# Start-up credits, zero-count waits and the completion counter of the last sweep in a seven-sweep graph kernel

A Trainium2 kernel in raw Bass, reviewed for correctness before it was run.

## The reference

~~~python
import numpy as np
import jax
import jax.numpy as jnp
def _softmax(x, axis=-1):
    return jax.nn.softmax(x, axis=axis)
def _gelu(x):
    return jax.nn.gelu(x, approximate=True)
def _silu(x):
    return jax.nn.silu(x)
def _sigmoid(x):
    return jax.nn.sigmoid(x)
def _layernorm(x, axis=-1, eps=1e-5):
    m = jnp.mean(x, axis=axis, keepdims=True)
    v = jnp.var(x, axis=axis, keepdims=True)
    return (x - m) / jnp.sqrt(v + eps)
def _scatter_add(tgt, idx, src, axis=0):
    return tgt.at[idx].add(src)
def _segment_sum(src, seg, n):
    return jax.ops.segment_sum(src, seg, n)
kernel_name = 'mk_adj_preln_d4_adj_64_ae8ba7'
def setup_inputs(seed: int = 0):
    np.random.seed(seed)
    _w = jnp.asarray
    def _rec_inputs():
        import jax
        import jax.numpy as jnp
        _gk = jax.random.key(seed)
        x = -0.000929 + 1 * jax.random.normal(jax.random.fold_in(_gk, 1), (8192, 64), jnp.float32)
        _a = jax.random.bernoulli(jax.random.fold_in(_gk, 2), 0.00195312, (8192, 8192))
        _a = jnp.logical_or(_a, jnp.eye(8192, dtype=bool))
        _af = _a.astype(jnp.float32)
        _af = _af * jax.random.uniform(jax.random.fold_in(_gk, 3), (8192, 8192), jnp.float32, 0.05, 1)
        adj = _af
        return x, adj
    x, adj = _rec_inputs()
    def _L0_gnn_setup():
        import jax, jax.numpy as jnp
        import numpy as np
        HOP = 2
        N = 16384
        HIDDEN = 64
        key = jax.random.key(seed)
        k1, k2, k3 = jax.random.split(key, 3)
        user_embs = jax.random.normal(k1, (N, HIDDEN), dtype=jnp.float32)
        adj = jax.random.uniform(k2, (N, N), dtype=jnp.float32)
        limit = float(np.sqrt(6.0 / (2 * HIDDEN + HIDDEN)))
        W = jax.random.uniform(k3, (HOP, 2 * HIDDEN, HIDDEN), dtype=jnp.float32, minval=-limit, maxval=limit)
        return {'user_embs': user_embs, 'adj': adj, 'W': W}
    _L0_gnn_all = _L0_gnn_setup()
    _L0_gnn_in = {k: v for k, v in _L0_gnn_all.items() if k in ('W', )}
    del _L0_gnn_all
    def _L1_gnn_setup():
        import jax, jax.numpy as jnp
        import numpy as np
        N = 10000
        DIM = 64
        F_CONST = 1.0
        B_CONST = 0.1
        R_CONST = 0.01
        key = jax.random.key(seed)
        k1, k2 = jax.random.split(key)
        t = jnp.zeros((1,), dtype=jnp.float32)
        x = jax.random.uniform(k1, (N, DIM), dtype=jnp.float32)
        A = jax.random.uniform(k2, (N, N), dtype=jnp.float32)
        return {'t': t, 'x': x, 'A': A}
    _L1_gnn_all = _L1_gnn_setup()
    _L1_gnn_in = {k: v for k, v in _L1_gnn_all.items() if k in ('t', )}
    del _L1_gnn_all
    def _L2_gnn_setup():
        import jax, jax.numpy as jnp
        import numpy as np
        N = 8192
        DIN = 64
        DH = 64
        DOUT = 64
        SPARSITY = 0.01
        key = jax.random.key(seed)
        ks = jax.random.split(key, 9)
        x = jax.random.normal(ks[0], (N, DIN), dtype=jnp.float32)
        A = (jax.random.uniform(ks[1], (N, N)) < SPARSITY).astype(jnp.float32)
        left_weights = jax.random.normal(ks[2], (N, N), dtype=jnp.float32)
        def lin(k, fan_in, fan_out):
            k1, k2 = jax.random.split(k)
            bound = 1.0 / np.sqrt(fan_in)
            W = jax.random.uniform(k1, (fan_out, fan_in), minval=-bound, maxval=bound, dtype=jnp.float32)
            b = jax.random.uniform(k2, (fan_out,), minval=-bound, maxval=bound, dtype=jnp.float32)
            return (W, b)
        W0, b0 = lin(ks[3], DIN, DH)
        W1, b1 = lin(ks[4], DH, DH)
        W2, b2 = lin(ks[5], DH, DOUT)
        return {'x': x, 'A': A, 'left_weights': left_weights, 'W0': W0, 'b0': b0, 'W1': W1, 'b1': b1, 'W2': W2, 'b2': b2}
    _L2_gnn_all = _L2_gnn_setup()
    _L2_gnn_in = {k: v for k, v in _L2_gnn_all.items() if k in ('W0', 'b0', 'W1', 'b1', 'W2', 'b2', )}
    del _L2_gnn_all
    def _L3_gnn_setup():
        import jax, jax.numpy as jnp
        import numpy as np
        N = 16384
        IN_C = 64
        OUT_C = 64
        key = jax.random.key(seed)
        k1, k2, k3 = jax.random.split(key, 3)
        g_data = jax.random.normal(k1, (N, IN_C), dtype=jnp.float32)
        g_adj = jax.random.uniform(k2, (N, N), dtype=jnp.float32)
        bound = 1.44 * np.sqrt(6.0 / (IN_C + OUT_C))
        W = jax.random.uniform(k3, (IN_C, OUT_C), dtype=jnp.float32, minval=-bound, maxval=bound)
        return {'g_data': g_data, 'g_adj': g_adj, 'W': W}
    _L3_gnn_all = _L3_gnn_setup()
    _L3_gnn_in = {k: v for k, v in _L3_gnn_all.items() if k in ('W', )}
    del _L3_gnn_all
    return {
        "x": x,
        "adj": adj,
        "L0_gnn_W": _L0_gnn_in["W"],
        "L1_gnn_t": _L1_gnn_in["t"],
        "L2_gnn_W0": _L2_gnn_in["W0"],
        "L2_gnn_b0": _L2_gnn_in["b0"],
        "L2_gnn_W1": _L2_gnn_in["W1"],
        "L2_gnn_b1": _L2_gnn_in["b1"],
        "L2_gnn_W2": _L2_gnn_in["W2"],
        "L2_gnn_b2": _L2_gnn_in["b2"],
        "L3_gnn_W": _L3_gnn_in["W"],
    }
def reference(x, adj, L0_gnn_W, L1_gnn_t, L2_gnn_W0, L2_gnn_b0, L2_gnn_W1, L2_gnn_b1, L2_gnn_W2, L2_gnn_b2, L3_gnn_W):
    import jax
    import jax.numpy as jnp
    def _L0_gnn_ref(user_embs, adj, W):
        import jax, jax.numpy as jnp
        import numpy as np
        HOP = 2
        N = 16384
        HIDDEN = 64
        x = user_embs
        for k in range(HOP):
            agg = adj @ x
            x = jnp.tanh(jnp.concatenate([agg, x], axis=1) @ W[k])
        return x
    def _L1_gnn_ref(t, x, A):
        import jax, jax.numpy as jnp
        import numpy as np
        N = 10000
        DIM = 64
        F_CONST = 1.0
        B_CONST = 0.1
        R_CONST = 0.01
        Ax = A @ x
        outer = R_CONST * jnp.sum(x * Ax, axis=1, keepdims=True)
        return F_CONST - B_CONST * x - outer
    def _L2_gnn_ref(x, A, left_weights, W0, b0, W1, b1, W2, b2):
        import jax, jax.numpy as jnp
        import numpy as np
        N = 8192
        DIN = 64
        DH = 64
        DOUT = 64
        SPARSITY = 0.01
        w = left_weights * A
        for W, b in ((W0, b0), (W1, b1), (W2, b2)):
            x = w @ x
            x = x @ W.T + b
        return x
    def _L3_gnn_ref(g_data, g_adj, W):
        import jax, jax.numpy as jnp
        import numpy as np
        N = 16384
        IN_C = 64
        OUT_C = 64
        n = g_adj.shape[0]
        a = g_adj + jnp.eye(n, dtype=g_adj.dtype)
        deg = a.sum(axis=1)
        dinv = jnp.where(deg > 0, deg ** (-0.5), 0.0)
        a_norm = dinv[:, None] * a * dinv[None, :]
        out = a_norm @ g_data
        out = out @ W
        return out
    h = jnp.maximum(_layernorm(x, axis=-1), 0.0)
    x = x + _L0_gnn_ref(h, adj, L0_gnn_W)
    h = jnp.maximum(_layernorm(x, axis=-1), 0.0)
    x = x + _L1_gnn_ref(L1_gnn_t, h, adj)
    h = jnp.maximum(_layernorm(x, axis=-1), 0.0)
    x = x + _L2_gnn_ref(h, adj, adj, L2_gnn_W0, L2_gnn_b0, L2_gnn_W1, L2_gnn_b1, L2_gnn_W2, L2_gnn_b2)
    h = jnp.maximum(_layernorm(x, axis=-1), 0.0)
    x = x + _L3_gnn_ref(h, adj, L3_gnn_W)
    return x
_drawn_inputs = setup_inputs
def setup_inputs(seed=0):
    import zlib
    import numpy as np
    out = dict(_drawn_inputs(seed))
    spreads = {}
    factors = {'L2_gnn_b1': 4.743, 'L2_gnn_b2': 8.0}
    for name, (base, spread) in spreads.items():
        noise = np.random.default_rng([zlib.crc32(name.encode()), seed]).standard_normal(out[name].shape)
        drawn = base * np.exp(spread * noise) if base else spread * noise
        out[name] = jnp.asarray(drawn.astype(out[name].dtype))
    for name, factor in factors.items():
        out[name] = (out[name] * factor).astype(out[name].dtype)
    return out
~~~

## The kernel before

This version passed the check below.

~~~python
from contextlib import ExitStack
import concourse.bass as bass
from concourse import mybir
F32 = mybir.dt.float32
I32 = mybir.dt.int32
ALU = mybir.AluOpType
ACT = mybir.ActivationFunctionType
AX = mybir.AxisListType.X
P = 128
D = 64
SW = 1024
NT = SW // P
NQ = 4
BANK = 512
NI = SW // BANK
SWEEPS = 7
EPS = 1e-5
F_CONST, B_CONST, R_CONST = 1.0, 0.1, 0.01
TINY = 1.1754944e-38
RSQRT_GUESS = float(0x5F3759DF)
TURNED = (1, 2, 7)
BY_SQUARE = (4, 5, 6)
def graph_layers(nc, x, adj, wstack, wcat, bias, eye, out):
    NTILES = x.shape[1]
    T = NTILES // NT
    assert adj.shape[0] == T * T * NQ and T >= 2
    TRI = T * (T - 1) // 2
    FIRST_USED = [0] + list(range(T - 1, 0, -1))
    def strip_of(k, s):
        return s if k % 2 else (T - 1) - s
    def tri_index(k, s, u):
        return T * (T - 1) + (k - 2) * TRI + s * (s - 1) // 2 + u
    def stage_index(k, s):
        return T * s if k == 1 else T * T + (k - 2) * (TRI + T) + s * (s + 1) // 2
    def first_shared(k, s):
        return (T - 1) * s + T if k == 1 else stage_index(k, s) + 1
    def square_index(k, s):
        if k == 3:
            return s * (s - 1) // 2
        return TRI + (k - 4) * (TRI + T) + s * (s + 1) // 2
    def strips_before(k, s):
        return T * (k - 1) + s
    def over_strips(eng, k, strip):
        strip(k, 0)
        if k == 1 and T > 2:
            with eng.Fori(1, T - 1) as s:
                strip(k, s)
            strip(k, T - 1)
        else:
            with eng.Fori(1, T) as s:
                strip(k, s)
    def is_first(s):
        return isinstance(s, int) and s == 0
    def is_last(s):
        return isinstance(s, int) and s == T - 1
    with ExitStack() as ctx:
        def sb(name, shape, dt=F32):
            return ctx.enter_context(nc.sbuf_tensor(name, shape, dt))
        def ps(name, shape):
            return ctx.enter_context(nc.psum_tensor(name, shape, F32))
        def sem(name):
            return ctx.enter_context(nc.semaphore(name))
        diag = sb("diag", [P, NQ, 2, SW])
        tri = sb("tri", [P, NQ, 2, SW])
        sq = sb("sq", [P, NQ, 2, SW])
        row_sums = sq[:, 0]
        result = sq[:, :, :, :].rearrange("p q b i -> p (q b i)")[:, 0:T * NT * D].rearrange(
            "p (t d) -> p t d", d=D)
        vecs = sb("vecs", [P, NTILES, 2, D])
        resid = sb("resid", [P, NTILES, D])
        partial = sb("partial", [P, NTILES * P])
        stage = sb("stage", [P, 2, NT // 2, 2, D])
        alone_sb = sb("alone_sb", [P, SW])
        shared_sb = sb("shared_sb", [P, SW])
        new_x = sb("new_x", [P, NT, D])
        cen = sb("cen", [P, NT, D])
        cen2 = sb("cen2", [P, NT, D])
        small = sb("small", [P, 6, NT])
        degree = sb("degree", [P, NTILES])
        dinv = sb("dinv", [P, NTILES])
        dtmp = sb("dtmp", [P, 4, NTILES])
        w_top = sb("w_top", [P, SWEEPS, D])
        w_cat = sb("w_cat", [P, 2, D])
        bias_sb = sb("bias_sb", [P, 3, D])
        ident = sb("ident", [P, P])
        zeros = sb("zeros", [P, P], mybir.dt.bfloat16)
        ones = sb("ones", [P, 2])
        alone_ps = ps("alone_ps", [P, NI, BANK])
        shared_ps = ps("shared_ps", [P, NI, BANK])
        turn_ps = ps("turn_ps", [P, NI, BANK])
        post_ps = ps("post_ps", [P, BANK])
        deg_ps = ps("deg_ps", [P, BANK])
        x_loaded = [sem("x_loaded_first"), sem("x_loaded_rest")]
        w_loaded = sem("w_loaded")
        consts_set = sem("consts_set")
        diag_landed = [sem(f"diag_landed{q}") for q in range(NQ)]
        tri_landed = [sem(f"tri_landed{q}") for q in range(NQ)]
        diag_used = [sem(f"diag_used{q}") for q in range(NQ)]
        tri_used = [sem(f"tri_used{q}") for q in range(NQ)]
        sq_ready = [sem(f"sq_ready{q}") for q in range(NQ)]
        sq_free = [sem(f"sq_free{q}") for q in range(NQ)]
        stage_ready = [sem(f"stage_ready{j}") for j in range(2)]
        stage_free = [sem(f"stage_free{j}") for j in range(2)]
        vec_ready = sem("vec_ready")
        rows_added = sem("rows_added")
        deg_done = sem("deg_done")
        deg_copied = sem("deg_copied")
        alone_done = sem("alone_done")
        alone_copied = sem("alone_copied")
        shared_done = sem("shared_done")
        shared_copied = sem("shared_copied")
        partial_kept = sem("partial_kept")
        turned = sem("turned")
        turn_copied = sem("turn_copied")
        post_done = sem("post_done")
        tanh_ready = sem("tanh_ready")
        resid_kept = sem("resid_kept")
        step = sem("step")
        out_ready = sem("out_ready")
        out_stored = sem("out_stored")
        turns_before = {1: 0, 2: T, 7: 2 * T}
        def computed(eng, *values):
            for v in values:
                if isinstance(v, bass.AP):
                    (eng.lower_ap_dma if v.tensor.name == adj.tensor.name else eng.lower_ap)(v)
                elif not isinstance(v, int):
                    eng.compute_val(v)
        def apart(eng):
            eng.wait_ge(consts_set, 1)
        block = ctx.enter_context(nc.Block())
        @block.sync
        def _(sp):
            for n, c in enumerate(FIRST_USED):
                sp.dma_start(resid[:, c * NT:(c + 1) * NT, :],
                             x[:, c * NT:(c + 1) * NT, :]).then_inc(x_loaded[min(n, 1)], 16)
            def load_d(k, s):
                i = strip_of(k, s)
                first = i * (T + 1) * NQ
                for q in range(NQ):
                    computed(sp, adj[first + q], strips_before(k, s),
                             NQ * T * (s - 1) + q + 1 if k == 1 else 0)
                    if not (k == 1 and is_first(s)):
                        sp.wait_ge(diag_used[q], strips_before(k, s))
                        if k == 1:
                            sp.wait_ge(rows_added, NQ * T * (s - 1) + q + 1)
                    sp.dma_start(diag[:, q].rearrange("p b i -> p (b i)"), adj[first + q]).then_inc(
                        diag_landed[q], 16)
            def load_t(k, i, j, n, added):
                first = (i * T + j) * NQ
                for q in range(NQ):
                    computed(sp, adj[first + q], n)
                    if added is not None:
                        sp.wait_ge(rows_added, added + q + 1)
                    sp.wait_ge(tri_used[q], n)
                    sp.dma_start(tri[:, q].rearrange("p b i -> p (b i)"), adj[first + q]).then_inc(
                        tri_landed[q], 16)
            def strip(k, s):
                i = strip_of(k, s)
                if k == 1 or not is_first(s):
                    load_d(k, s)
                if k == 1:
                    if not is_last(s):
                        with sp.Fori(0, T - 1 - s) as a:
                            load_t(k, i, (T - 1) - a, (T - 1) * s + a, NQ * (T * s + a))
                    if not is_first(s):
                        with sp.Fori(0, s) as j:
                            load_t(k, i, j, (T - 2) * s + (T - 1) + j,
                                   NQ * ((T - 1) * s + (T - 1) + j))
                elif not is_first(s):
                    with sp.Fori(0, s) as u:
                        load_t(k, i, strip_of(k, u), tri_index(k, s, u), None)
            for k in range(1, SWEEPS + 1):
                if k == 2:
                    sp.wait_ge(rows_added, NQ * T * T)
                over_strips(sp, k, strip)
        @block.gpsimd
        def _(pool):
            nc.gpsimd.memset(zeros[:, :], 0.0)
            nc.gpsimd.memset(ones[:, :], 1.0).then_inc(consts_set, 1)
            pool.dma_start(ident[:, :], eye).then_inc(w_loaded, 16)
            for h in range(2):
                pool.dma_start(w_top[h * D:(h + 1) * D], wstack.rearrange("k a b -> a k b")).then_inc(
                    w_loaded, 16)
            pool.dma_start(w_cat[:, :, :], wcat.rearrange("k a b -> a k b")).then_inc(w_loaded, 16)
            pool.dma_start(bias_sb[:, :, :], bias).then_inc(w_loaded, 16)
            def put(j, n, half, strips=None):
                for h in range(2):
                    tiles = bass.ds(j * NT + h * (NT // 2), NT // 2)
                    computed(pool, n, *([] if strips is None else [strips]), vecs[:, tiles, 0 if half is None else half, :])
                    apart(pool)
                    pool.wait_ge(stage_free[h], n)
                    if strips is not None and h == 0:
                        pool.wait_ge(vec_ready, strips)
                    if half is None:
                        nc.gpsimd.tensor_copy(stage[:, h], vecs[:, tiles, :, :]).then_inc(
                            stage_ready[h], 1)
                    else:
                        nc.gpsimd.tensor_copy(stage[:, h, :, half, :],
                                              vecs[:, tiles, half, :]).then_inc(stage_ready[h], 1)
            def strip(k, s):
                f = (k - 1) % 2
                n = stage_index(k, s)
                if k == 1 and is_first(s):
                    pool.wait_ge(vec_ready, 1)
                elif is_first(s):
                    pool.wait_ge(vec_ready, T * k)
                put(strip_of(k, s), n, f)
                if k == 1 and not is_last(s):
                    with pool.Fori(0, T - 1 - s) as a:
                        put((T - 1) - a, n + 1 + a, f, strips=a + 2)
                if not is_first(s):
                    with pool.Fori(0, s) as u:
                        number = first_shared(k, s) + u
                        if k < SWEEPS:
                            put(strip_of(k, u), number, None, strips=T * k + u + 1)
                        else:
                            put(strip_of(k, u), number, f)
            for k in range(1, SWEEPS + 1):
                over_strips(pool, k, strip)
        @block.scalar
        def _(act):
            def square(q, src, landed, landings, m, squared):
                act.wait_ge(landed[q], landings)
                act.wait_ge(sq_free[q], m)
                nc.scalar.activation(sq[:, q], src[:, q], ACT.Square).then_inc(squared[q], 1)
            def post(k, s):
                i = strip_of(k, s)
                act.wait_ge(post_done, strips_before(k, s) + 1)
                z = post_ps[:, :].rearrange("p (t d) -> p t d", d=D)
                if k == 1:
                    nc.scalar.activation(vecs[:, bass.ds(i * NT, NT), 1, :], z,
                                         ACT.Tanh).then_inc(vec_ready, 1)
                else:
                    act.wait_ge(resid_kept, s)
                    nc.scalar.activation(new_x[:, :, :], z, ACT.Tanh).then_inc(tanh_ready, 1)
            def copy_turned(k, s):
                other = D * (k % 2)
                act.wait_ge(turned, turns_before[k] + s + 1)
                act.wait_ge(post_done, strips_before(k, s))
                nc.scalar.activation(shared_sb[other:other + D, :],
                                     turn_ps[other:other + D].rearrange("p b i -> p (b i)"),
                                     ACT.Copy).then_inc(turn_copied, 1)
            def strip(k, s):
                if k in TURNED:
                    if k < SWEEPS and not is_first(s):
                        post(k, s - 1)
                    copy_turned(k, s)
                if k in BY_SQUARE:
                    m = square_index(k, s)
                    for q in range(NQ):
                        square(q, diag, diag_landed, 16 * ((T - 1) * (k - 1) + s + 1), m, diag_used)
                if 3 <= k <= 6 and not is_first(s):
                    with act.Fori(0, s) as u:
                        m = square_index(k, s) + (0 if k == 3 else 1) + u
                        for q in range(NQ):
                            square(q, tri, tri_landed, 16 * (tri_index(k, s, u) + 1), m,
                                   tri_used if k in (4, 5) else sq_ready)
                if k == SWEEPS and not is_first(s):
                    store(s - 1)
            def store(s):
                act.wait_ge(out_ready, s + 1)
                tiles = bass.ds(strip_of(SWEEPS, s) * NT, NT)
                act.dma_start(out[:, tiles, :], result[:, tiles, :]).then_inc(out_stored, 16)
            for k in range(1, SWEEPS + 1):
                if k == 3:
                    act.wait_ge(deg_done, T)
                over_strips(act, k, strip)
                if k < 3:
                    post(k, T - 1)
            store(T - 1)
            act.wait_ge(out_stored, 16 * T)
        @block.tensor
        def _(pe):
            def add_zero(bank, cols, **flags):
                return nc.tensor.matmul(bank[0:cols, 0:1], zeros[:, 0:cols], zeros[:, 0:1],
                                        skip_group_check=True, **flags)
            def alone(k, src, n, begins, ready, value, freed, turn):
                f = (k - 1) % 2
                other = D * (1 - f)
                for q in range(NQ):
                    h = q // 2
                    if q % 2 == 0:
                        pe.wait_ge(stage_ready[h], n + 1)
                    pe.wait_ge(ready[q], value)
                    for i in range(NI):
                        for b in range(2):
                            last = nc.tensor.matmul(
                                alone_ps[b * D:(b + 1) * D, i, :], stage[:, h, 2 * (q % 2) + b, f, :],
                                src[:, q, b, i * BANK:(i + 1) * BANK],
                                start=begins and q == 0, stop=False, skip_group_check=True)
                            if q == 2 and i == 0 and b == 0:
                                last.then_inc(stage_free[0], 1)
                    last.then_inc(freed[q], 1)
                    if q % 2 == 1 and turn:
                        for t in range(NT // 2):
                            last = nc.tensor.matmul(
                                turn_ps[other:other + D, h, t * P:(t + 1) * P],
                                stage[:, h, t, f, :], ident[:, :], start=True, stop=True)
                        if h == 1:
                            last.then_inc(turned, 1)
                add_zero(alone_ps[:, 0], D, start=False, stop=False).then_inc(stage_free[1], 1)
            def shared(k, n, n_tri, m):
                for q in range(NQ):
                    h = q // 2
                    if q % 2 == 0:
                        pe.wait_ge(stage_ready[h], n + 1)
                    if k in (1, 2, 3, 6):
                        pe.wait_ge(tri_landed[q], 16 * (n_tri + 1))
                    if k in (3, 6):
                        pe.wait_ge(sq_ready[q], m + 1)
                    if k in (4, 5):
                        pe.wait_ge(tri_used[q], n_tri + 1)
                    for b in range(2):
                        both = stage[:, h, 2 * (q % 2) + b].rearrange("p g d -> p (g d)")
                        for i in range(NI):
                            cols = slice(i * BANK, (i + 1) * BANK)
                            ends = b == 1 and i == NI - 1
                            if k in (3, 6):
                                of_a, of_w = [nc.tensor.matmul(
                                    shared_ps[g * D:(g + 1) * D, i, :], both[:, g * D:(g + 1) * D],
                                    src[:, q, b, cols], start=False, stop=False,
                                    skip_group_check=True) for g, src in enumerate((tri, sq))]
                                first = of_a
                                if ends:
                                    of_a.then_inc(tri_used[q], 1)
                                    of_w.then_inc(sq_free[q], 1)
                            else:
                                src, used = (tri, tri_used) if k < 3 else (sq, sq_free)
                                first = nc.tensor.matmul(shared_ps[:, i, :], both,
                                                         src[:, q, b, cols], start=False,
                                                         stop=False, skip_group_check=True)
                                if ends:
                                    first.then_inc(used[q], 1)
                            if q == 2 and b == 0 and i == 0:
                                first.then_inc(stage_free[0], 1)
                add_zero(shared_ps[:, 0], P, start=False, stop=False).then_inc(stage_free[1], 1)
            def bounds(bank, opens):
                for i in range(NI):
                    last = add_zero(bank[:, i], P, start=opens, stop=not opens)
                return last
            def post(k, s):
                f = (k - 1) % 2
                before = strips_before(k, s)
                pe.wait_ge(alone_copied, before + 1)
                pe.wait_ge(shared_copied, before + 1)
                if k in TURNED:
                    pe.wait_ge(turn_copied, turns_before[k] + s + 1)
                if k < SWEEPS:
                    pe.wait_ge(vec_ready, T + before)
                else:
                    pe.wait_ge(vec_ready, SWEEPS * T)
                    pe.wait_ge(out_ready, s)
                rows = slice(0, P) if k in TURNED else slice(f * D, (f + 1) * D)
                w_shared = w_cat[:, k - 1, :] if k < 3 else w_top[rows, k - 1, :]
                for t in range(NT):
                    nc.tensor.matmul(post_ps[:, t * D:(t + 1) * D], alone_sb[:, t * P:(t + 1) * P],
                                     w_top[:, k - 1, :], start=True, stop=False)
                    last = nc.tensor.matmul(post_ps[:, t * D:(t + 1) * D],
                                            shared_sb[rows, t * P:(t + 1) * P], w_shared,
                                            start=False, stop=True)
                last.then_inc(post_done, 1)
            def sum_degrees(s):
                pe.wait_ge(rows_added, NQ * T * (s + 1))
                pe.wait_ge(deg_copied, s)
                for t in range(NT):
                    for b in range(2):
                        last = nc.tensor.matmul(deg_ps[:, t:t + 1], row_sums[:, b, t * P:(t + 1) * P],
                                                ones[:, 0:1], start=b == 0, stop=b == 1)
                last.then_inc(deg_done, 1)
            def strip(k, s):
                n = stage_index(k, s)
                if k == 1 and not is_first(s):
                    sum_degrees(s - 1)
                pe.wait_ge(alone_copied, strips_before(k, s))
                if k in TURNED:
                    pe.wait_ge(turn_copied, turns_before[k] + s)
                if k in BY_SQUARE:
                    alone(k, sq, n, True, diag_used, strips_before(k, s) + 1, sq_free, False)
                else:
                    alone(k, diag, n, True, diag_landed, 16 * ((T - 1) * (k - 1) + s + 1), diag_used,
                          k in TURNED)
                if k == 2 and is_first(s):
                    sum_degrees(T - 1)
                if k == 1 and not is_last(s):
                    with pe.Fori(0, T - 1 - s) as a:
                        alone(k, tri, n + 1 + a, False, tri_landed, 16 * ((T - 1) * s + a + 1),
                              tri_used, False)
                if k < SWEEPS:
                    bounds(alone_ps, False).then_inc(alone_done, 1)
                if not is_first(s):
                    post(k, s - 1)
                    if k < SWEEPS:
                        pe.wait_ge(partial_kept, strips_before(k, s))
                        bounds(shared_ps, True)
                        with pe.Fori(0, s) as u:
                            if k == 1:
                                shared(k, first_shared(k, s) + u, (T - 2) * s + (T - 1) + u, None)
                            else:
                                m = (0 if k == 3 else TRI) + s * (s - 1) // 2 + u
                                shared(k, n + 1 + u, tri_index(k, s, u), m)
                        bounds(shared_ps, False).then_inc(shared_done, 1)
                    else:
                        with pe.Fori(0, s) as u:
                            alone(k, tri, n + 1 + u, False, tri_landed,
                                  16 * (tri_index(k, s, u) + 1), tri_used, False)
                if k == SWEEPS:
                    bounds(alone_ps, False).then_inc(alone_done, 1)
            pe.wait_ge(consts_set, 1)
            pe.wait_ge(w_loaded, 16 * 5)
            for k in range(1, SWEEPS + 1):
                over_strips(pe, k, strip)
                post(k, T - 1)
        @block.vector
        def _(dve):
            class Steps:
                def __init__(self, base):
                    self.base, self.n = base, 0
                def then(self, ins):
                    self.n += 1
                    ins.then_inc(step, 1)
                    dve.wait_ge(step, self.base + self.n)
            def spread(col, n=NT):
                return col.rearrange("p (t o) -> p t o", o=1).broadcast_to([P, n, D])
            def rsqrt(steps, y, v, t):
                steps.then(nc.vector.tensor_scalar(y.bitcast(I32), v.bitcast(I32), -0.5, RSQRT_GUESS,
                                                   ALU.mult, ALU.add))
                for _ in range(3):
                    steps.then(nc.vector.tensor_tensor(t, y, y, ALU.mult))
                    steps.then(nc.vector.scalar_tensor_tensor(out=t, in0=t, scalar=-0.5, in1=v,
                                                              op0=ALU.mult, op1=ALU.mult))
                    steps.then(nc.vector.scalar_tensor_tensor(out=y, in0=t, scalar=1.5, in1=y,
                                                              op0=ALU.add, op1=ALU.mult))
            def norm(steps, src, dst, scale=None):
                total, mean, var, t, y = (small[:, c, :] for c in range(5))
                steps.then(nc.vector.reduce_sum(total, src, AX))
                steps.then(nc.vector.tensor_scalar(mean, total, 1.0 / D, None, ALU.mult))
                steps.then(nc.vector.tensor_tensor(cen[:, :, :], src, spread(mean), ALU.subtract))
                steps.then(nc.vector.tensor_tensor(cen2[:, :, :], cen[:, :, :], cen[:, :, :],
                                                   ALU.mult))
                steps.then(nc.vector.reduce_sum(total, cen2[:, :, :], AX))
                steps.then(nc.vector.tensor_scalar(var, total, 1.0 / D, EPS, ALU.mult, ALU.add))
                rsqrt(steps, y, var, t)
                if scale is not None:
                    steps.then(nc.vector.tensor_tensor(y, y, scale, ALU.mult))
                nc.vector.scalar_tensor_tensor(out=dst, in0=cen[:, :, :], scalar=0.0, in1=spread(y),
                                               op0=ALU.max, op1=ALU.mult).then_inc(vec_ready, 1)
            def keep(x_i):
                nc.vector.tensor_copy(x_i, new_x[:, :, :]).then_inc(resid_kept, 1)
            KEPT_BEFORE = {2: 0, 3: T, 6: 2 * T, 7: 3 * T}
            POST_STEPS = {1: 0, 2: 17, 3: 21, 4: 0, 5: 0, 6: 19, 7: 1}
            steps_used = [0]
            def post(k, s):
                i = strip_of(k, s)
                tiles = bass.ds(i * NT, NT)
                z = post_ps[:, :].rearrange("p (t d) -> p t d", d=D)
                x_i = resid[:, tiles, :]
                v_next = vecs[:, tiles, k % 2, :]
                steps = Steps(steps_used[0] + POST_STEPS[k] * s)
                computed(dve, x_i, v_next, vecs[:, tiles, 0, :], dinv[:, tiles], result[:, tiles, :])
                if k == 2:
                    dve.wait_ge(tanh_ready, s + 1)
                else:
                    dve.wait_ge(post_done, strips_before(k, s) + 1)
                if k < SWEEPS:
                    dve.wait_ge(vec_ready, strips_before(k + 1, s))
                else:
                    dve.wait_ge(vec_ready, SWEEPS * T)
                    dve.wait_ge(out_ready, s)
                if k in KEPT_BEFORE:
                    dve.wait_ge(resid_kept, KEPT_BEFORE[k] + (s if k < SWEEPS else 0))
                if k == 2:
                    steps.then(nc.vector.tensor_tensor(new_x[:, :, :], new_x[:, :, :], x_i, ALU.add))
                    norm(steps, new_x[:, :, :], v_next)
                    keep(x_i)
                elif k == 3:
                    h = vecs[:, tiles, 0, :]
                    dot = small[:, 5, :]
                    mul = nc.vector.tensor_tensor(cen[:, :, :], z, h, ALU.mult)
                    steps.then(mul)
                    steps.then(nc.vector.reduce_sum(dot, cen[:, :, :], AX))
                    steps.then(nc.vector.tensor_scalar(dot, dot, -R_CONST, F_CONST, ALU.mult,
                                                       ALU.add))
                    steps.then(nc.vector.scalar_tensor_tensor(out=cen2[:, :, :], in0=h,
                                                              scalar=-B_CONST, in1=spread(dot),
                                                              op0=ALU.mult, op1=ALU.add))
                    steps.then(nc.vector.tensor_tensor(new_x[:, :, :], x_i, cen2[:, :, :], ALU.add))
                    norm(steps, new_x[:, :, :], v_next)
                    keep(x_i)
                elif k in (4, 5):
                    b = bias_sb[:, k - 4:k - 3, :].broadcast_to([P, NT, D])
                    add = nc.vector.tensor_tensor(v_next, z, b, ALU.add)
                    add.then_inc(vec_ready, 1)
                elif k == 6:
                    b = bias_sb[:, 2:3, :].broadcast_to([P, NT, D])
                    add = nc.vector.tensor_tensor(cen[:, :, :], z, b, ALU.add)
                    steps.then(add)
                    steps.then(nc.vector.tensor_tensor(new_x[:, :, :], x_i, cen[:, :, :], ALU.add))
                    norm(steps, new_x[:, :, :], v_next, scale=dinv[:, tiles])
                    keep(x_i)
                elif k == 7:
                    mul = nc.vector.tensor_tensor(cen[:, :, :], z, spread(dinv[:, tiles]), ALU.mult)
                    steps.then(mul)
                    done = nc.vector.tensor_tensor(result[:, tiles, :], x_i, cen[:, :, :], ALU.add)
                    done.then_inc(out_ready, 1)
                assert k == 1 or steps.n == POST_STEPS[k], (k, steps.n)
            def copy_alone(k, s):
                dve.wait_ge(alone_done, strips_before(k, s) + 1)
                dve.wait_ge(post_done, strips_before(k, s))
                nc.vector.tensor_copy(alone_sb[:, :], alone_ps[:, :, :].rearrange(
                    "p b i -> p (b i)")).then_inc(alone_copied, 1)
            def copy_shared(k, s):
                i = strip_of(k, s)
                fin = slice(D * ((k - 1) % 2), D * ((k - 1) % 2) + D)
                beg = slice(D * (k % 2), D * (k % 2) + D)
                cols = bass.ds(i * SW, SW)
                banks = shared_ps[:, :, :].rearrange("p b i -> p (b i)")
                computed(dve, partial[fin, cols], partial[beg, cols])
                if is_first(s) or k == SWEEPS:
                    if k > 1:
                        apart(dve)
                    dve.wait_ge(post_done, strips_before(k, s))
                    if k == 1:
                        nc.vector.memset(shared_sb[fin, :], 0.0).then_inc(shared_copied, 1)
                    else:
                        nc.vector.tensor_copy(shared_sb[fin, :], partial[fin, cols]).then_inc(
                            shared_copied, 1)
                    if k < SWEEPS:
                        nc.vector.memset(partial[beg, cols], 0.0).then_inc(partial_kept, 1)
                    return
                dve.wait_ge(shared_done, (T - 1) * (k - 1) + s)
                if k == 1:
                    nc.vector.tensor_copy(shared_sb[fin, :], banks[fin]).then_inc(shared_copied, 1)
                else:
                    nc.vector.tensor_tensor(shared_sb[fin, :], banks[fin], partial[fin, cols],
                                            ALU.add).then_inc(shared_copied, 1)
                nc.vector.tensor_copy(partial[beg, cols], banks[beg]).then_inc(partial_kept, 1)
            def add_rows(src, landed, landings, n, begins=False):
                for q in range(NQ):
                    dve.wait_ge(landed[q], landings)
                    if begins and q == 0:
                        nc.vector.tensor_copy(row_sums, src[:, q]).then_inc(rows_added, 1)
                        continue
                    dve.wait_ge(rows_added, NQ * n + q)
                    nc.vector.tensor_tensor(row_sums, row_sums, src[:, q], ALU.add).then_inc(
                        rows_added, 1)
            def copy_degrees(s):
                dve.wait_ge(deg_done, s + 1)
                nc.vector.tensor_copy(degree[:, bass.ds(s * NT, NT)], deg_ps[:, 0:NT]).then_inc(
                    deg_copied, 1)
            def inverse_roots():
                steps = Steps(steps_used[0])
                deg, floor, y, t = (dtmp[:, c, :] for c in range(4))
                dve.wait_ge(deg_copied, T)
                steps.then(nc.vector.tensor_scalar(deg, degree[:, :], 1.0, None, ALU.add))
                steps.then(nc.vector.tensor_scalar(floor, deg, TINY, None, ALU.max))
                rsqrt(steps, y, floor, t)
                steps.then(nc.vector.scalar_tensor_tensor(out=dinv[:, :], in0=deg, scalar=0.0, in1=y,
                                                          op0=ALU.is_gt, op1=ALU.mult))
                steps_used[0] += steps.n
            def strip(k, s):
                if k == 1:
                    if not is_first(s):
                        copy_degrees(s - 1)
                    add_rows(diag, diag_landed, 16 * (s + 1), T * s, begins=True)
                    if not is_last(s):
                        with dve.Fori(0, T - 1 - s) as a:
                            add_rows(tri, tri_landed, 16 * ((T - 1) * s + a + 1), T * s + 1 + a)
                    if is_first(s):
                        copy_shared(k, s)
                    copy_alone(k, s)
                    if not is_first(s):
                        with dve.Fori(0, s) as j:
                            add_rows(tri, tri_landed, 16 * ((T - 2) * s + T + j),
                                     (T - 1) * s + T + j)
                        copy_shared(k, s)
                    return
                if not is_first(s):
                    post(k, s - 1)
                if is_first(s) or k == SWEEPS:
                    copy_shared(k, s)
                    copy_alone(k, s)
                else:
                    copy_alone(k, s)
                    copy_shared(k, s)
                if k == 2 and is_first(s):
                    copy_degrees(T - 1)
                    inverse_roots()
            for n, c in enumerate(FIRST_USED):
                tiles = slice(c * NT, (c + 1) * NT)
                if n < 2:
                    dve.wait_ge(x_loaded[n], 16 if n == 0 else 16 * (T - 1))
                if n:
                    dve.wait_ge(vec_ready, n)
                steps = Steps(steps_used[0])
                norm(steps, resid[:, tiles, :], vecs[:, tiles, 0, :])
                steps_used[0] += steps.n
            dve.wait_ge(w_loaded, 16 * 5)
            for k in range(1, SWEEPS + 1):
                if k > 1:
                    dve.wait_ge(partial_kept, T * (k - 1))
                over_strips(dve, k, strip)
                if k > 1:
                    post(k, T - 1)
                    steps_used[0] += POST_STEPS[k] * T
def kernel(x, adj, L0_gnn_W, L1_gnn_t, L2_gnn_W0, L2_gnn_b0, L2_gnn_W1, L2_gnn_b1, L2_gnn_W2,
           L2_gnn_b2, L3_gnn_W):
    import numpy as np
    import concourse.bacc as bacc
    from concourse import mybir as mb
    from concourse.bass_utils import run_bass_kernel_spmd
    n = x.shape[0]
    t = n // SW
    a = {}
    a["x_rows"] = np.ascontiguousarray(np.asarray(x).reshape(n // P, P, D).transpose(1, 0, 2))
    a["adj_units"] = np.ascontiguousarray(
        np.asarray(adj).reshape(t, SW, t, NQ, 2, P).transpose(0, 2, 3, 5, 4, 1)).reshape(
            t * t * NQ, P, 2 * SW)
    w0 = np.asarray(L0_gnn_W)
    eye = np.eye(P, dtype=np.float32)
    a["w_right"] = np.stack([w0[0, :D], w0[1, :D], eye[:D, :D], np.asarray(L2_gnn_W0).T,
                             np.asarray(L2_gnn_W1).T, np.asarray(L2_gnn_W2).T, np.asarray(L3_gnn_W)])
    a["w_concat"] = np.stack([w0[0], np.concatenate([w0[1, D:], w0[1, :D]])])
    a["bias_rows"] = np.ascontiguousarray(np.broadcast_to(
        np.stack([np.asarray(b) for b in (L2_gnn_b0, L2_gnn_b1, L2_gnn_b2)]), (P, 3, D)))
    a["eye"] = eye
    nc = bacc.Bacc("TRN2", target_bir_lowering=False, num_devices=1)
    aps = [nc.dram_tensor(name, v.shape, mb.dt.float32, kind="ExternalInput").ap()
           for name, v in a.items()]
    out = nc.dram_tensor("out_rows", a["x_rows"].shape, mb.dt.float32, kind="ExternalOutput").ap()
    graph_layers(nc, *aps, out)
    r = run_bass_kernel_spmd(nc, [a], core_ids=[0])
    rows = r.results[0]["out_rows"]
    return np.ascontiguousarray(rows.transpose(1, 0, 2)).reshape(n, D)
~~~

## The change

The change removes waits that ask a semaphore for a count of zero. Where the first count is a Python integer, the wait is dropped through `after`. Where it comes from a loop register on `deg_copied`, `resid_kept` or `sq_free`, the semaphore receives one starting credit from a GpSimd memset, and every wait on it is raised by `STARTED`. The last sweep counts its finished strips on `vec_ready`, so `out_ready` disappears and PE and DVE each use one formula for all sweeps.

~~~diff
--- before.py
+++ after.py
@@ -114,18 +114,22 @@
         turn_copied = sem("turn_copied")
         post_done = sem("post_done")
         tanh_ready = sem("tanh_ready")
         resid_kept = sem("resid_kept")
+        STARTED = 1
+        started = [deg_copied, resid_kept, *sq_free]
         step = sem("step")
-        out_ready = sem("out_ready")
         out_stored = sem("out_stored")
         turns_before = {1: 0, 2: T, 7: 2 * T}
         def computed(eng, *values):
             for v in values:
                 if isinstance(v, bass.AP):
                     (eng.lower_ap_dma if v.tensor.name == adj.tensor.name else eng.lower_ap)(v)
                 elif not isinstance(v, int):
                     eng.compute_val(v)
+        def after(eng, sem, count):
+            if not (isinstance(count, int) and count <= 0):
+                eng.wait_ge(sem, count)
         def apart(eng):
             eng.wait_ge(consts_set, 1)
         block = ctx.enter_context(nc.Block())
         @block.sync
@@ -150,18 +154,20 @@
                 for q in range(NQ):
                     computed(sp, adj[first + q], n)
                     if added is not None:
                         sp.wait_ge(rows_added, added + q + 1)
-                    sp.wait_ge(tri_used[q], n)
+                    after(sp, tri_used[q], n)
                     sp.dma_start(tri[:, q].rearrange("p b i -> p (b i)"), adj[first + q]).then_inc(
                         tri_landed[q], 16)
             def strip(k, s):
                 i = strip_of(k, s)
                 if k == 1 or not is_first(s):
                     load_d(k, s)
                 if k == 1:
                     if not is_last(s):
-                        with sp.Fori(0, T - 1 - s) as a:
+                        if is_first(s):
+                            load_t(k, i, T - 1, 0, None)
+                        with sp.Fori(1 if is_first(s) else 0, T - 1 - s) as a:
                             load_t(k, i, (T - 1) - a, (T - 1) * s + a, NQ * (T * s + a))
                     if not is_first(s):
                         with sp.Fori(0, s) as j:
                             load_t(k, i, j, (T - 2) * s + (T - 1) + j,
@@ -174,9 +180,10 @@
                     sp.wait_ge(rows_added, NQ * T * T)
                 over_strips(sp, k, strip)
         @block.gpsimd
         def _(pool):
-            nc.gpsimd.memset(zeros[:, :], 0.0)
+            for s_ in started:
+                nc.gpsimd.memset(zeros[:, :], 0.0).then_inc(s_, STARTED)
             nc.gpsimd.memset(ones[:, :], 1.0).then_inc(consts_set, 1)
             pool.dma_start(ident[:, :], eye).then_inc(w_loaded, 16)
             for h in range(2):
                 pool.dma_start(w_top[h * D:(h + 1) * D], wstack.rearrange("k a b -> a k b")).then_inc(
@@ -187,9 +194,9 @@
                 for h in range(2):
                     tiles = bass.ds(j * NT + h * (NT // 2), NT // 2)
                     computed(pool, n, *([] if strips is None else [strips]), vecs[:, tiles, 0 if half is None else half, :])
                     apart(pool)
-                    pool.wait_ge(stage_free[h], n)
+                    after(pool, stage_free[h], n)
                     if strips is not None and h == 0:
                         pool.wait_ge(vec_ready, strips)
                     if half is None:
                         nc.gpsimd.tensor_copy(stage[:, h], vecs[:, tiles, :, :]).then_inc(
@@ -220,9 +227,9 @@
         @block.scalar
         def _(act):
             def square(q, src, landed, landings, m, squared):
                 act.wait_ge(landed[q], landings)
-                act.wait_ge(sq_free[q], m)
+                act.wait_ge(sq_free[q], STARTED + m)
                 nc.scalar.activation(sq[:, q], src[:, q], ACT.Square).then_inc(squared[q], 1)
             def post(k, s):
                 i = strip_of(k, s)
                 act.wait_ge(post_done, strips_before(k, s) + 1)
@@ -230,14 +237,14 @@
                 if k == 1:
                     nc.scalar.activation(vecs[:, bass.ds(i * NT, NT), 1, :], z,
                                          ACT.Tanh).then_inc(vec_ready, 1)
                 else:
-                    act.wait_ge(resid_kept, s)
+                    act.wait_ge(resid_kept, STARTED + s)
                     nc.scalar.activation(new_x[:, :, :], z, ACT.Tanh).then_inc(tanh_ready, 1)
             def copy_turned(k, s):
                 other = D * (k % 2)
                 act.wait_ge(turned, turns_before[k] + s + 1)
-                act.wait_ge(post_done, strips_before(k, s))
+                after(act, post_done, strips_before(k, s))
                 nc.scalar.activation(shared_sb[other:other + D, :],
                                      turn_ps[other:other + D].rearrange("p b i -> p (b i)"),
                                      ACT.Copy).then_inc(turn_copied, 1)
             def strip(k, s):
@@ -257,9 +264,9 @@
                                    tri_used if k in (4, 5) else sq_ready)
                 if k == SWEEPS and not is_first(s):
                     store(s - 1)
             def store(s):
-                act.wait_ge(out_ready, s + 1)
+                act.wait_ge(vec_ready, strips_before(SWEEPS + 1, s) + 1)
                 tiles = bass.ds(strip_of(SWEEPS, s) * NT, NT)
                 act.dma_start(out[:, tiles, :], result[:, tiles, :]).then_inc(out_stored, 16)
             for k in range(1, SWEEPS + 1):
                 if k == 3:
@@ -344,13 +351,9 @@
                 pe.wait_ge(alone_copied, before + 1)
                 pe.wait_ge(shared_copied, before + 1)
                 if k in TURNED:
                     pe.wait_ge(turn_copied, turns_before[k] + s + 1)
-                if k < SWEEPS:
-                    pe.wait_ge(vec_ready, T + before)
-                else:
-                    pe.wait_ge(vec_ready, SWEEPS * T)
-                    pe.wait_ge(out_ready, s)
+                pe.wait_ge(vec_ready, T + before)
                 rows = slice(0, P) if k in TURNED else slice(f * D, (f + 1) * D)
                 w_shared = w_cat[:, k - 1, :] if k < 3 else w_top[rows, k - 1, :]
                 for t in range(NT):
                     nc.tensor.matmul(post_ps[:, t * D:(t + 1) * D], alone_sb[:, t * P:(t + 1) * P],
@@ -360,9 +363,9 @@
                                             start=False, stop=True)
                 last.then_inc(post_done, 1)
             def sum_degrees(s):
                 pe.wait_ge(rows_added, NQ * T * (s + 1))
-                pe.wait_ge(deg_copied, s)
+                pe.wait_ge(deg_copied, STARTED + s)
                 for t in range(NT):
                     for b in range(2):
                         last = nc.tensor.matmul(deg_ps[:, t:t + 1], row_sums[:, b, t * P:(t + 1) * P],
                                                 ones[:, 0:1], start=b == 0, stop=b == 1)
@@ -370,11 +373,11 @@
             def strip(k, s):
                 n = stage_index(k, s)
                 if k == 1 and not is_first(s):
                     sum_degrees(s - 1)
-                pe.wait_ge(alone_copied, strips_before(k, s))
+                after(pe, alone_copied, strips_before(k, s))
                 if k in TURNED:
-                    pe.wait_ge(turn_copied, turns_before[k] + s)
+                    after(pe, turn_copied, turns_before[k] + s)
                 if k in BY_SQUARE:
                     alone(k, sq, n, True, diag_used, strips_before(k, s) + 1, sq_free, False)
                 else:
                     alone(k, diag, n, True, diag_landed, 16 * ((T - 1) * (k - 1) + s + 1), diag_used,
@@ -460,15 +463,11 @@
                 if k == 2:
                     dve.wait_ge(tanh_ready, s + 1)
                 else:
                     dve.wait_ge(post_done, strips_before(k, s) + 1)
-                if k < SWEEPS:
-                    dve.wait_ge(vec_ready, strips_before(k + 1, s))
-                else:
-                    dve.wait_ge(vec_ready, SWEEPS * T)
-                    dve.wait_ge(out_ready, s)
+                dve.wait_ge(vec_ready, strips_before(k + 1, s))
                 if k in KEPT_BEFORE:
-                    dve.wait_ge(resid_kept, KEPT_BEFORE[k] + (s if k < SWEEPS else 0))
+                    dve.wait_ge(resid_kept, STARTED + KEPT_BEFORE[k] + (s if k < SWEEPS else 0))
                 if k == 2:
                     steps.then(nc.vector.tensor_tensor(new_x[:, :, :], new_x[:, :, :], x_i, ALU.add))
                     norm(steps, new_x[:, :, :], v_next)
                     keep(x_i)
@@ -499,14 +498,14 @@
                     keep(x_i)
                 elif k == 7:
                     mul = nc.vector.tensor_tensor(cen[:, :, :], z, spread(dinv[:, tiles]), ALU.mult)
                     steps.then(mul)
-                    done = nc.vector.tensor_tensor(result[:, tiles, :], x_i, cen[:, :, :], ALU.add)
-                    done.then_inc(out_ready, 1)
+                    nc.vector.tensor_tensor(result[:, tiles, :], x_i, cen[:, :, :],
+                                            ALU.add).then_inc(vec_ready, 1)
                 assert k == 1 or steps.n == POST_STEPS[k], (k, steps.n)
             def copy_alone(k, s):
                 dve.wait_ge(alone_done, strips_before(k, s) + 1)
-                dve.wait_ge(post_done, strips_before(k, s))
+                after(dve, post_done, strips_before(k, s))
                 nc.vector.tensor_copy(alone_sb[:, :], alone_ps[:, :, :].rearrange(
                     "p b i -> p (b i)")).then_inc(alone_copied, 1)
             def copy_shared(k, s):
                 i = strip_of(k, s)
@@ -517,9 +516,9 @@
                 computed(dve, partial[fin, cols], partial[beg, cols])
                 if is_first(s) or k == SWEEPS:
                     if k > 1:
                         apart(dve)
-                    dve.wait_ge(post_done, strips_before(k, s))
+                    after(dve, post_done, strips_before(k, s))
                     if k == 1:
                         nc.vector.memset(shared_sb[fin, :], 0.0).then_inc(shared_copied, 1)
                     else:
                         nc.vector.tensor_copy(shared_sb[fin, :], partial[fin, cols]).then_inc(
@@ -549,9 +548,9 @@
                     deg_copied, 1)
             def inverse_roots():
                 steps = Steps(steps_used[0])
                 deg, floor, y, t = (dtmp[:, c, :] for c in range(4))
-                dve.wait_ge(deg_copied, T)
+                dve.wait_ge(deg_copied, STARTED + T)
                 steps.then(nc.vector.tensor_scalar(deg, degree[:, :], 1.0, None, ALU.add))
                 steps.then(nc.vector.tensor_scalar(floor, deg, TINY, None, ALU.max))
                 rsqrt(steps, y, floor, t)
                 steps.then(nc.vector.scalar_tensor_tensor(out=dinv[:, :], in0=deg, scalar=0.0, in1=y,
~~~

## The check

The check is the build for the chip, then a run in the instruction-level simulator with its race detector on. The run must end, and the outputs must be finite and agree with the reference within bounds. The ways it can end:

A. it passes
B. a data race: two accesses to the same memory (SBUF, PSUM or DRAM) that nothing orders, a PSUM bank conflict among them
C. a semaphore race: a wait that different increments can meet, or an increment or clear that is not ordered with a wait and can change what the wait sees
D. deadlock or hang: instructions wait on each other for ever, whether the build finds the cycle, the simulator stops, or the run times out
E. NaN or inf turns up in an output or on the way
F. wrong values: finite, but they differ from the reference by more than the check allows
G. a read of memory that was never written or still holds another tile's data, or an access out of bounds
H. the build refuses the kernel: no space, an operand or instruction that the hardware rules do not allow, or a check of the builder such as low-precision accumulation
I. the chip stops the program with an error

## The review, before the run

Here T = 8192/1024 = 8, NQ = 4 and SWEEPS = 7.

**Credits on `deg_copied`, `resid_kept` and `sq_free`.** Each now has two incrementing engines, so a wait could in principle be met by the wrong one.
- `deg_copied`: Pool makes it 1. PE's first `pe.wait_ge(deg_copied, STARTED + s)` needs 1. DVE's first increment follows `deg_done`, which PE signals only after that wait. `sum_degrees(7)` needs 8, the credit plus seven copies. `inverse_roots` needs 9, the credit plus eight.
- `resid_kept`: ACT and DVE both wait for 1 + s in sweep 2. DVE's first `keep` comes after its own wait for 1, so Pool's credit precedes it. Sweeps 3, 6 and 7 need 1+8+s, 1+16+s and 1+24, which match the `keep` counts.
- `sq_free[q]`: ACT waits for `STARTED + m` before each square. PE increments only after reading that square, behind `sq_ready`, `tri_used` or `diag_used`. The m-th release gives 1+m. Sweep 4 starts at m = 28, after the 28 squares of sweep 3.

All waits on these three semaphores were raised; none keeps the old count.

**`vec_ready` in place of `out_ready`.** The opening norms give 8, ACT's sweep 1 brings it to 16, and DVE's sweeps 2 to 6 bring it to 56. Sweep 7 brings it to 64.
- DVE waits `strips_before(8, s)` = 56+s.
- PE waits `T + before` = 8+48+s = 56+s.
- ACT's store waits 57+s.

For PE and DVE these equal the old pairs of 56 on `vec_ready` and s on `out_ready`; ACT's equals the old s+1 on `out_ready`. Pool's sweep-7 wait for 56 precedes the staging on which the first new increment depends. From sweep 2 on, only DVE increments the semaphore.

**Peeled first `tri` load.** `load_t(k, i, T - 1, 0, None)` has the unit and n of the old a = 0 trip; the loop then starts at 1. The dropped wait was on `rows_added >= q+1`, which is the addition of `diag`. No earlier load or reader of `tri` exists, so nothing needs protection. The second load still waits `rows_added >= 4+q+1` and `tri_used >= 1`. PE and DVE have then both read the first unit, and two loads never share `tri_landed[q]` in flight. The count stays at 7 units for strip 0. `Fori(1, 7)` is not empty.

**Dropped zero waits.** `after` skips only Python integers at or below zero. That covers the first `stage_free`, `tri_used`, `post_done`, `alone_copied` and `turn_copied` waits of sweep 1. A wait for zero orders nothing. Loop-valued counts still produce a wait.

**Deadlock.** Pool issues the six credits before any wait or loop, so no consumer of a credit can block its producer.

**Build.** `STARTED + m` is an integer plus a loop expression, a form already used in `turns_before[k] + s + 1`. One semaphore fewer is allocated. No operand shape changes, and the static `adj[first + q]` form was already used for the first `diag` load.

**Numerics and uninitialised reads.** No arithmetic changed. `zeros` still ends as zero before `consts_set`, which PE awaits.

**Least trusted place.** `nc.gpsimd.memset(zeros[:, :], 0.0).then_inc(s_, STARTED)` runs six times over the same bytes with no wait between the writes. This is an unsynchronised same-engine write after write, which the kernel otherwise has only on PE. The Trainium skill's "GPSIMD Engine Reference" page limits its warning to a Pool instruction that reads partitions another core wrote. Here each core rewrites its own 16 partitions with the same value, and nothing reads in between. The old code already relied on Pool's program order, since the `ones` memset alone signalled that `zeros` was ready. A strict race detector could still object.

Chances: A 82%, B 8%, C 4%, D 2%, E 0.5%, F 1%, G 0.5%, H 1.5%, I 0.5%.

Forecast: A

## The result

The version failed with a data race.

~~~text
RaceCondition: Single-core race (core 0)
WRITE(zeros) without proper synchronization with prior op WRITE(zeros) which is Pool instruction #5, but this WRITE is only synchronized with Pool instructions through #4.
Prior Instruction I-986 :  PL Memset out=[dt.bfloat16@zeros_set:[[128, 128], [1, 128]]] mode=Const constant=0  update:S[deg_copied]++1
Current Instruction I-987 :  PL Memset out=[dt.bfloat16@zeros_set:[[128, 128], [1, 128]]] mode=Const constant=0  update:S[resid_kept]++1
~~~

## The repair

A later version passed the same check. Against the failing version:

~~~diff
--- before.py
+++ after.py
@@ -181,8 +181,9 @@
                 over_strips(sp, k, strip)
         @block.gpsimd
         def _(pool):
-            for s_ in started:
-                nc.gpsimd.memset(zeros[:, :], 0.0).then_inc(s_, STARTED)
+            for c, count in enumerate(started):
+                nc.gpsimd.memset(zeros[:, c * 16:(c + 1) * 16], 0.0).then_inc(count, STARTED)
+            nc.gpsimd.memset(zeros[:, len(started) * 16:], 0.0)
             nc.gpsimd.memset(ones[:, :], 1.0).then_inc(consts_set, 1)
             pool.dma_start(ident[:, :], eye).then_inc(w_loaded, 16)
             for h in range(2):
~~~

## Why

The fault is in the new opening of the GpSimd block:

`for s_ in started:`
`nc.gpsimd.memset(zeros[:, :], 0.0).then_inc(s_, STARTED)`

The list is `started = [deg_copied, resid_kept, *sq_free]`. With `NQ = 4` that makes six memsets. Each writes all 128 partitions and all 128 columns of `zeros`, and Pool executes no wait between them. Each increments a different semaphore, but an increment orders a later instruction only if something waits on it.

The two instructions in the message are the first two trips, as their updates show. I-986 carries `update:S[deg_copied]++1` and I-987 carries `update:S[resid_kept]++1`, which are the first two entries of `started`. Both outputs are the same `[128, 128]` region of `zeros`. The detector numbers the first memset Pool instruction #5 and finds the second synchronized only through #4. It therefore does not take Pool's program order as ordering two writes to the same bytes. The later trips repeat the pattern, but only this pair is reported.

The version before had one memset of `zeros` and one of `ones`. These are different tensors, so no pair of writes overlapped. The fault came from needing six instructions to carry six credits and reusing one destination for all of them.

The repair keeps six credit-carrying memsets and gives each its own destination: `zeros[:, c * 16:(c + 1) * 16]`. For c = 0 to 5 these cover columns 0 to 95. The added `nc.gpsimd.memset(zeros[:, len(started) * 16:], 0.0)` covers columns 96 to 127. All 128 columns are written exactly once, so no write-after-write is left to order. This removes the overlap itself and does not merely hide it from the checker.

The last memset of the repair is about completeness. Without it columns 96 to 127 would never be written, and PE reads up to `zeros[:, 0:128]` in `add_zero`. It has no part in the race. Using `enumerate` only supplies the slice index, and renaming `s_` to `count` changes nothing.

The repair leaves everything else in the change alone, and the repaired version passed. The credits and raised waits, the dropped zero waits, the peeled `tri` load and the move from `out_ready` to `vec_ready` are therefore not the cause, and they hold in that run.

In both passing versions the final write of `zeros` carries no semaphore. PE learns of it through `consts_set`, which the later `ones` memset increments. The detector accepted that, so an increment on a Pool memset evidently covers earlier Pool memsets for a waiter on another engine.

A Pool wait on each credit before the next memset might also satisfy the detector; that is not run. The evidence does not show what Pool instructions #1 to #4 are.

## On a chip

Harm on a chip is not to be expected, though nothing was run on one. The Trainium skill's GPSIMD Engine Reference says each Q7 core serves its own 16 partitions and starts the next instruction when its share of the last is finished; here every write stores the same zero and nothing reads `zeros` between the memsets. This is an inference from that page and the code.

## The review in hindsight

The review found the exact line and described it rightly as "an unsynchronised same-engine write after write, which the kernel otherwise has only on PE". It granted that "A strict race detector could still object", but discounted this and forecast A, leaving 8% on B.

Two steps went wrong. It used the chip's rule, that the skill page "limits its warning to a Pool instruction that reads partitions another core wrote", to answer a question about the race detector. Identical values and private partitions are reasons to expect no harm on a chip, but the check counts two accesses that nothing orders.

It also argued that "The old code already relied on Pool's program order". That precedent is a different case: `zeros` and `ones` do not overlap, and PE there waits on a semaphore raised by a later Pool instruction. It says nothing about one Pool instruction overwriting another's output with no wait.

The code held the nearer precedent. In `add_rows`, DVE waits for its own earlier increment with `dve.wait_ge(rows_added, NQ * n + q)` before it reads and rewrites `row_sums` in an addition, and `Steps.then` waits after every increment. There DVE buys ordering between its own dependent instructions with a wait, and the new Pool loop has none.

The counts for the credits and for `vec_ready` were worked out correctly, and the passing repair leaves them unchanged.

## What to carry to other kernels

When a change repeats an instruction only to carry more semaphore increments, check whether the copies write the same bytes. This detector reported two Pool writes to one region as a race even though both stored zero and stood in program order. An increment without a wait orders nothing for the next instruction on the same engine. Giving each carrier a disjoint slice, while still covering the whole tile, passed the check.
